# Ordering of the ScalarE and VectorE reads of the picked-token PSUM tile in a hand-synchronised GNN plus routed-attention kernel

A Trainium2 kernel in raw Bass, reviewed for correctness before it was run.

## The reference

~~~python
import numpy as np
import jax
import jax.numpy as jnp
def _softmax(x, axis=-1):
    return jax.nn.softmax(x, axis=axis)
def _gelu(x):
    return jax.nn.gelu(x, approximate=True)
def _silu(x):
    return jax.nn.silu(x)
def _sigmoid(x):
    return jax.nn.sigmoid(x)
def _layernorm(x, axis=-1, eps=1e-05):
    m = jnp.mean(x, axis=axis, keepdims=True)
    v = jnp.var(x, axis=axis, keepdims=True)
    return (x - m) / jnp.sqrt(v + eps)
def _scatter_add(tgt, idx, src, axis=0):
    return tgt.at[idx].add(src)
def _segment_sum(src, seg, n):
    return jax.ops.segment_sum(src, seg, n)
kernel_name = 'mk_adj_ffn_d1_adj_r2_6334aa'
def setup_inputs(seed: int=0):
    np.random.seed(seed)
    _w = jnp.asarray
    def _rec_inputs():
        import jax
        import jax.numpy as jnp
        _gk = jax.random.key(seed)
        x = -0.0002422 + 1 * jax.random.normal(jax.random.fold_in(_gk, 1), (32, 256, 512), jnp.float32)
        _w = (1.0 + jnp.arange(256, dtype=jnp.float32)) ** (-0.5)
        _w = _w / _w.mean()
        _pij = jnp.clip(0.03125 * _w[:, None] * _w[None, :], 0.0, 1.0)
        _a = jax.random.uniform(jax.random.fold_in(_gk, 2), (32, 256, 256)) < _pij
        adj = _a.astype(jnp.int32)
        return (x, adj)
    x, adj = _rec_inputs()
    def _L0_gnn_setup():
        import jax, jax.numpy as jnp
        import numpy as np
        IN_DIM = 512
        OUT_DIM = 512
        BATCH = 128
        NUM_OBJS = 100
        key = jax.random.key(seed)
        k1, k2, k3, k4, k5 = jax.random.split(key, 5)
        stdv = 1.0 / np.sqrt(OUT_DIM)
        feature = jax.random.normal(k1, (BATCH, NUM_OBJS, IN_DIM), dtype=jnp.float32)
        graph = jax.random.randint(k2, (BATCH, NUM_OBJS, NUM_OBJS), 0, 2, dtype=jnp.int32)
        weight = jax.random.uniform(k3, (IN_DIM, OUT_DIM), dtype=jnp.float32, minval=-stdv, maxval=stdv)
        wq = jax.random.uniform(k4, (IN_DIM, OUT_DIM), dtype=jnp.float32, minval=-stdv, maxval=stdv)
        wk = jax.random.uniform(k5, (IN_DIM, OUT_DIM), dtype=jnp.float32, minval=-stdv, maxval=stdv)
        return {'feature': feature, 'graph': graph, 'weight': weight, 'wq': wq, 'wk': wk}
    _L0_gnn_all = _L0_gnn_setup()
    _L0_gnn_in = {k: v for k, v in _L0_gnn_all.items() if k in ('weight', 'wq', 'wk')}
    del _L0_gnn_all
    def _L0_ffn_setup():
        import jax, jax.numpy as jnp
        import numpy as np
        CAPACITY_FACTOR = 0.5
        NUM_HEADS = 16
        key = jax.random.key(seed)
        ks = jax.random.split(key, 6)
        B, N, D = (4, 2048, 512)
        s = 1.0 / np.sqrt(D)
        return {'token_inputs': jax.random.normal(ks[0], (B, N, D), jnp.float32), 'Wg': jax.random.normal(ks[1], (D, 1), jnp.float32) * s, 'Wq': jax.random.normal(ks[2], (D, D), jnp.float32) * s, 'Wk': jax.random.normal(ks[3], (D, D), jnp.float32) * s, 'Wv': jax.random.normal(ks[4], (D, D), jnp.float32) * s, 'Wo': jax.random.normal(ks[5], (D, D), jnp.float32) * s}
    _L0_ffn_all = _L0_ffn_setup()
    _L0_ffn_in = {k: v for k, v in _L0_ffn_all.items() if k in ('Wg', 'Wq', 'Wk', 'Wv', 'Wo')}
    del _L0_ffn_all
    return {'x': x, 'adj': adj, 'L0_gnn_weight': _L0_gnn_in['weight'], 'L0_gnn_wq': _L0_gnn_in['wq'], 'L0_gnn_wk': _L0_gnn_in['wk'], 'L0_ffn_Wg': _L0_ffn_in['Wg'], 'L0_ffn_Wq': _L0_ffn_in['Wq'], 'L0_ffn_Wk': _L0_ffn_in['Wk'], 'L0_ffn_Wv': _L0_ffn_in['Wv'], 'L0_ffn_Wo': _L0_ffn_in['Wo']}
def reference(x, adj, L0_gnn_weight, L0_gnn_wq, L0_gnn_wk, L0_ffn_Wg, L0_ffn_Wq, L0_ffn_Wk, L0_ffn_Wv, L0_ffn_Wo):
    import jax
    import jax.numpy as jnp
    def _L0_gnn_ref(feature, graph, weight, wq, wk):
        import jax, jax.numpy as jnp
        import numpy as np
        IN_DIM = 512
        OUT_DIM = 512
        BATCH = 128
        NUM_OBJS = 100
        output = jnp.einsum('bni,io->bno', feature, weight)
        q = jnp.einsum('bni,io->bno', feature, wq)
        k = jnp.einsum('bni,io->bno', feature, wk)
        alpha = jnp.einsum('bno,bmo->bnm', q, k)
        alpha = jnp.maximum(alpha, 0.0) * (graph != 0).astype(alpha.dtype)
        alpha = jax.nn.softmax(alpha, axis=1)
        return jnp.einsum('bnm,bmo->bno', alpha, output)
    def _L0_ffn_ref(token_inputs, Wg, Wq, Wk, Wv, Wo):
        import jax, jax.numpy as jnp
        import numpy as np
        CAPACITY_FACTOR = 0.5
        NUM_HEADS = 16
        B, N, D = token_inputs.shape
        C = int(N * CAPACITY_FACTOR)
        H = NUM_HEADS
        dh = D // H
        gate = jax.nn.sigmoid((token_inputs @ Wg)[..., 0])
        _, idx = jax.lax.top_k(gate, C)
        attn_in = jnp.take_along_axis(token_inputs, idx[..., None], axis=1)
        q = (attn_in @ Wq).reshape(B, C, H, dh)
        k = (attn_in @ Wk).reshape(B, C, H, dh)
        v = (attn_in @ Wv).reshape(B, C, H, dh)
        scores = jnp.einsum('bqhd,bkhd->bhqk', q, k) / jnp.sqrt(jnp.float32(dh))
        attn = jax.nn.softmax(scores, axis=-1)
        o = jnp.einsum('bhqk,bkhd->bqhd', attn, v).reshape(B, C, D) @ Wo
        gate_sel = jnp.take_along_axis(gate, idx, axis=1)
        out = jnp.zeros_like(token_inputs)
        out = out.at[jnp.arange(B)[:, None], idx].set(o * gate_sel[..., None])
        return out
    x = x + _L0_gnn_ref(_layernorm(x, axis=-1), adj, L0_gnn_weight, L0_gnn_wq, L0_gnn_wk)
    x = x + _L0_ffn_ref(_layernorm(x, axis=-1), L0_ffn_Wg, L0_ffn_Wq, L0_ffn_Wk, L0_ffn_Wv, L0_ffn_Wo)
    return x
_drawn_inputs = setup_inputs
def setup_inputs(seed=0):
    import zlib
    import numpy as np
    out = dict(_drawn_inputs(seed))
    spreads = {}
    factors = {}
    for name, (base, spread) in spreads.items():
        noise = np.random.default_rng([zlib.crc32(name.encode()), seed]).standard_normal(out[name].shape)
        drawn = base * np.exp(spread * noise) if base else spread * noise
        out[name] = jnp.asarray(drawn.astype(out[name].dtype))
    for name, factor in factors.items():
        out[name] = (out[name] * factor).astype(out[name].dtype)
    return out
~~~

## The kernel before

This version failed with a data race:

~~~text
PsumBankConflict: PSUM bank conflict (core 0): Activation READ(bank2) and the earlier DVE READ(bank2) both use PSUM bank 2, partitions 0-31, and nothing orders them: the earlier instruction is DVE instruction #84 and engine Activation is only synchronized with DVE instructions through #83. Two engines may not access one 2048-byte PSUM bank within the same 32-partition quadrant at the same time, reads included and whether or not their bytes overlap (here partitions 0-127 on DVE and 0-127 on Activation): the bank is one single-ported RAM per partition and the hardware does not arbitrate. On trn2 the NEFF runs to completion and NRT reports TRAINIUM_NC_ERROR_TYPE_PSUM_COLLISION (NRT_EXEC_COMPLETED_WITH_ERR, code 1004), a colliding read can return corrupted data and a colliding Activation or DVE write is mostly dropped; measured for every pairing of a PE write, an Activation read or write and a DVE read or write in one block, clean across quadrants and across banks. Order the two with a semaphore wait, or put them on different banks. (neuron-cc's scheduler fences such pairs, in a pass concourse does not run; Tile serializes the accesses to each PSUM bank.)
[cut]
~~~

Parts that the change does not touch are left out, as marked.

~~~python
import math
from contextlib import ExitStack
import concourse.bass as bass
from concourse import mybir
def gnn_then_routed_attention(nc, x, adj_t, gnn_w, gnn_wq_t, gnn_wk_t, gate_w, wq, wk, wv, wo, out):
    fp32, fp16, i32 = mybir.dt.float32, mybir.dt.float16, mybir.dt.int32
    ALU, ACT, AX = mybir.AluOpType, mybir.ActivationFunctionType, mybir.AxisListType
    BATCHES, TOKENS, DIM = x.shape
    P = 128
    TC = TOKENS // P
    KC = DIM // P
    PICKED = TOKENS // 2
    HEADS = 16
    DH = DIM // HEADS
    GROUPS = P // DH
    EPS = 1e-5
    TINY = 2.0 ** -126
    FOLD = 2.0 ** -15
    assert PICKED == P and TC == 2 and KC == 4 and GROUPS == KC
    ctx = ExitStack()
    with ctx:
        def sb(name, shape, dt=fp32):
            return ctx.enter_context(nc.sbuf_tensor(name, shape, dt))
        def sem(name):
            return ctx.enter_context(nc.semaphore(name))
        def pair(name, shape):
            return [sb(f"{name}_hi", shape, fp16), sb(f"{name}_lo", shape, fp16)]
        NW = 7
        W_SLOTS = 5
# ... lines 30 to 101 left out
        banks = [ctx.enter_context(nc.psum_tensor(f"bank{i}", [P, DIM], fp32)) for i in range(8)]
        S, B = banks[:4], banks[4:]
# ... lines 104 to 175 left out
        gate_out_ready = sem("gate_out_ready")
        picked_psum = sem("picked_psum")
        picked_id_ready = sem("picked_id_ready")
        pick32_ready = sem("pick32_ready")
        picked_row_ready = sem("picked_row_ready")
# ... lines 181 to 218 left out
        WGROUPS = [(0, 2), (2, 3), (3, 6), (6, NW)]
# ... lines 220 to 280 left out
            pool.memset(eps[:, :], EPS).then_inc(consts_zeroed, 1)
            pool.memset(ident[:, :], 0.0).then_inc(consts_zeroed, 1)
            pool.memset(tie[:, :, :], 0.0).then_inc(consts_zeroed, 1)
            pool.memset(first_row[:, :], 0).then_inc(consts_zeroed, 1)
            pool.memset(batch_rows[:, :], TOKENS).then_inc(consts_zeroed, 1)
            pool.wait_ge(consts_zeroed, 6)
            pool.affine_select(out=ident[:, :], in_=ident[:, :], compare_op=ALU.not_equal, fill=1.0, base=0,
                               pattern=[[-1, P]], channel_multiplier=1).then_inc(consts_ready, 1)
            pool.memset(ones[:, :], 1.0).then_inc(consts_ready, 1)
            pool.iota(rank_row[:, :], pattern=[[1, P]], base=0, channel_multiplier=0,
                      allow_small_or_imprecise_dtypes=True).then_inc(consts_ready, 1)
            pool.affine_select(out=tie[:, :, :], in_=tie[:, :, :], compare_op=ALU.is_ge, fill=-TINY, base=0,
                               pattern=[[-P, TC], [1, TOKENS]], channel_multiplier=-1)\
                .then_inc(consts_ready, 1)
            pool.iota(z_id[:, :, 1], pattern=[[P, TC]], base=0, channel_multiplier=1,
                      allow_small_or_imprecise_dtypes=True).then_inc(consts_ready, 1)
            def inverse_std(n, b, moments_ready, var_ready, rstd_ready):
                pool.wait_ge(moments_ready, b * TC + TC)
                pool.tensor_tensor(var_eps[n][:, :], moments[n][:, :, 1], eps[:, :], ALU.add)\
                    .then_inc(var_ready, 1)
                pool.wait_ge(var_ready, b + 1)
                pool.tensor_tensor(rstd[n][:, :], var_eps[n][:, :], half_neg[:, :], ALU.pow)\
                    .then_inc(rstd_ready, 1)
            def weight_low(i):
                pool.wait_ge(w_hi_ready, min(i + 1, NW))
                pool.tensor_tensor(w_split[i][1][:, :, :].rearrange("p k n -> p (k n)"), w_raw[:, i % W_SLOTS, :],
                                   w_split[i][0][:, :, :].rearrange("p k n -> p (k n)"), ALU.subtract)\
                    .then_inc(w_low_by_pool, 1)
            inverse_std(0, 0, moments1_ready, var1_ready, rstd1_ready)
            weight_low(2)
            def period(t, half, par, gnn, attn, tail, nxt):
                if tail:
                    for i in range(2):
                        pool.wait_ge(o_sum_ready, (t - 2) * 2 + i + 1)
                        pool.tensor_tensor(
                            o_norm[:, 8 * i:8 * i + 8, :], o_sum[:, 8 * i:8 * i + 8, :],
                            o_rec[:, 8 * i:8 * i + 8].unsqueeze(2).to_broadcast([P, 8, DH]),
                            ALU.mult).then_inc(o_norm_ready, 1)
                if attn:
                    inverse_std(1, t - 1, moments2_ready, var2_ready, rstd2_ready)
                    for c in range(TC):
                        pool.wait_ge(xn2_hi_ready, (t - 1) * TC + c + 1)
                        pool.tensor_tensor(xn2_s[1][:, c, :], xn2[:, c, :], xn2_s[0][:, c, :], ALU.subtract)\
                            .then_inc(xn2_lo_ready, 1)
                if second(t):
                    weight_low(4)
                if tail:
                    buf, before = slot(half, par, 2)
                    if not (isinstance(t, int) and t < 4):
                        pool.wait_ge(gated_added[buf], before * 16)
                    pool.wait_ge(gated_ready, t - 2 + 1)
                    pool.wait_ge(out_stored[buf], before * 16 + 16)
                    pool.tensor_tensor(picked_row[buf][:, :], picked_id[buf][:, :], first_row[:, :], ALU.add)\
                        .then_inc(picked_row_ready, 1)
                    pool.drain()
                    pool.indirect_dma_start(out_rows, bass.IndirectOffsetOnAxis(
                        ap=picked_row[buf][:, :].bitcast(mybir.dt.uint32), axis=0), gated[buf][:, :], None,
                        compute_op=ALU.add).then_inc(gated_added[buf], 16)
                    pool.tensor_tensor(first_row[:, :], first_row[:, :], batch_rows[:, :], ALU.add)\
                        .then_inc(picked_row_ready, 1)
                if nxt:
                    inverse_std(0, t + 1, moments1_ready, var1_ready, rstd1_ready)
                if second(t):
                    weight_low(5)
                    pool.wait_ge(w_hi_ready, NW)
                    pool.tensor_scalar(w_raw[:, 6 % W_SLOTS, :], w_raw[:, 6 % W_SLOTS, :], w_scale[:, 6:7], None,
                                       ALU.mult).then_inc(w_scaled_by_pool, 1)
                    pool.wait_ge(w_scaled_by_pool, 1)
                    weight_low(6)
            periods(pool, period)
        @block.scalar
        def _(act):
            def high(dst, src, psum_sem, count, done, scale=1.0):
                act.wait_ge(psum_sem, count)
                act.activation(dst, src, ACT.Copy, scale=scale).then_inc(done, 1)
            def weight_high(i, k0, k1):
                act.activation(w_split[i][0][:, k0:k1, :].rearrange("p k n -> p (k n)"),
                               w_raw[:, i % W_SLOTS, k0 * DIM:k1 * DIM],
                               ACT.Copy, scale=w_scale[:, i:i + 1]).then_inc(w_hi_ready, 1)
            def scale_weight(i, g):
                act.wait_ge(w_scale_ready, g + 1)
                act.activation(w_raw[:, i % W_SLOTS, :], w_raw[:, i % W_SLOTS, :], ACT.Copy,
                               scale=w_scale[:, i:i + 1]).then_inc(w_scaled_ready, 1)
            def scaled_weight_high(i):
                act.wait_ge(w_scaled_ready, max(1, i - 2))
                act.activation(w_split[i][0][:, :, :].rearrange("p k n -> p (k n)"), w_raw[:, i % W_SLOTS, :],
                               ACT.Copy).then_inc(w_hi_ready, 1)
            def gnn_qk_high(k):
                high(gnn_qk[0][:, k, :], S[k][:, :], qk_psum, k + 1, qk_hi_ready, scale=FOLD)
            act.wait_ge(w_scale_ready, 1)
            weight_high(0, 0, KC // 2)
            weight_high(0, KC // 2, KC)
            gnn_qk_high(0)
            for i in range(2):
                high(xn_t[0][0][:, 2 * i:2 * i + 2, :].rearrange("p k n -> p (k n)"), ps_xt[i][:, :],
                     xt_psum, i + 1, xt_hi_ready)
            for k in range(1, KC):
                gnn_qk_high(k)
            scale_weight(2, 1)
            scaled_weight_high(2)
            def period(t, half, par, gnn, attn, tail, nxt):
                g, a, f = t, t - 1, t - 2
                if tail:
                    for i in range(2):
                        act.wait_ge(o_psum, f * 2 + i + 1)
                        act.activation(o_cross[:, 8 * i:8 * i + 8, :],
                                       ps_o[i][:, :].rearrange("p (h s d) -> p h s d", s=2, d=DH)[:, :, 1, :],
                                       ACT.Copy).then_inc(o_cross_ready, 1)
                    high(o_t[0][:, :, :].rearrange("p k n -> p (k n)"), ps_ot[:, :], ot_psum, f + 1, ot_hi_ready)
                def xqk_high(i):
                    high(xqk_t[0][:, 2 * i:2 * i + 2, :].rearrange("p k n -> p (k n)"), ps_xqk[i][:, :],
                         xqk_psum, g * 2 + i + 1, xqk_hi_ready)
                if gnn:
                    xqk_high(0)
                if second(t):
                    act.wait_ge(w_scale_ready, 3)
                    weight_high(3, 0, KC)
                    xqk_high(1)
                if attn:
                    for c in range(TC):
                        act.wait_ge(xn2_ready, a * TC + c + 1)
                        act.activation(xn2_s[0][:, c, :], xn2[:, c, :], ACT.Copy).then_inc(xn2_hi_ready, 1)
                if second(t):
                    scale_weight(4, 2)
                    scaled_weight_high(4)
                if tail:
                    buf_f, half_f = slot(half, par, 2)
                    act.wait_ge(proj_psum, f + 1)
                    if not (isinstance(t, int) and t < 4):
                        act.wait_ge(gated_added[buf_f], half_f * 16)
                    act.activation(gated[buf_f][:, :], ps_proj[:, :], ACT.Copy, scale=gate_out[buf_f][:, 0:1])\
                        .then_inc(gated_ready, 1)
                if gnn and not second(t):
                    xqk_high(1)
                if attn:
                    act.wait_ge(picked_psum, a + 1)
                    act.activation(z_exp[:, :], ps_picked[:, 0:1], ACT.Exp, scale=-1.0).then_inc(z_exp_ready, 1)
                    high(sel_t[0][:, :, :].rearrange("p k n -> p (k n)"), ps_sel[0][:, :],
                         sel_psum, a * 2 + 1, sel_hi_ready)
                if second(t):
                    scale_weight(5, 2)
                    scaled_weight_high(5)
                if attn:
                    high(q_t[0][:, :, :].rearrange("p k n -> p (k n)"), ps_q[:, :], q_psum, a + 1, q_hi_ready)
                    high(k_t[0][:, :, :].rearrange("p k n -> p (k n)"), ps_k[:, :], k_psum, a + 1, k_hi_ready)
                def xt_high():
                    for i in range(2):
                        high(xn_t[1 - par][0][:, 2 * i:2 * i + 2, :].rearrange("p k n -> p (k n)"), ps_xt[i][:, :],
                             xt_psum, (g + 1) * 2 + i + 1, xt_hi_ready)
                if nxt and not first(t):
                    xt_high()
                if gnn:
                    act.wait_ge(al_bias_ready, g + 1)
                    for c in range(TC):
                        act.activation(al_exp[:, c, :], al_relu[:, c, :], ACT.Exp, bias=al_bias[:, c:c + 1],
                                       scale=unscale_alpha, accum_out=al_sum[:, c:c + 1]).then_inc(al_exp_ready, 1)
                def exponentials(i):
                    act.wait_ge(s_bias_ready, a * GROUPS + i + 1)
                    for j in range(KC):
                        h = 4 * i + j
                        head = GROUPS * j + i
                        last = act.activation(e[:, i, j, :], ps_scores[i][:, j * P:j * P + P], ACT.Exp,
                                              bias=s_bias[:, h:h + 1], scale=unscale_scores,
                                              accum_out=e_sum[:, head:head + 1])
                    last.then_inc(e_ready, 1)
                if second(t):
                    act.wait_ge(w_scale_ready, 4)
                    weight_high(6, 0, KC)
                if attn:
                    exponentials(0)
                    exponentials(1)
                    exponentials(2)
                    exponentials(3)
                if gnn:
                    high(y[0][:, 1, :], ps_y[1][:, :], y_psum, g * TC + 2, y1_hi_ready)
                if first(t):
                    xt_high()
                if attn:
                    for i in range(GROUPS):
                        high(e_t[0][:, i, :, :].rearrange("p k n -> p (k n)"), ps_et[i][:, :],
                             et_psum, a * GROUPS + i + 1, et_hi_ready)
            periods(act, period)
        @block.vector
        def _(dve):
            def low(dst, src, hi, hi_sem, count, done, scale=None):
                dve.wait_ge(hi_sem, count)
                if scale is None:
                    ins = dve.tensor_tensor(dst, src, hi, ALU.subtract)
                else:
                    ins = dve.scalar_tensor_tensor(out=dst, in0=src, scalar=scale, in1=hi,
                                                   op0=ALU.mult, op1=ALU.subtract)
                ins.then_inc(done, 1)
            def weight_maximum(i):
                dve.wait_ge(w_loaded[i], 16)
                dve.tensor_reduce(w_max[:, i:i + 1], w_raw[:, i % W_SLOTS, :], AX.X, ALU.max,
                                  apply_absolute_value=True).then_inc(w_max_ready, 1)
            def weight_tops(g):
                lo, up = WGROUPS[g]
                n = up - lo
                dve.wait_ge(w_top_psum, g + 1)
                dve.tensor_reduce(w_top[0:n, g:g + 1], ps_bound[g][0:n, 0:P], AX.X, ALU.max)\
                    .then_inc(w_top_ready, 1)
                dve.wait_ge(w_top_ready, g + 1)
                dve.tensor_scalar(w_diag[0:n, g, 0:n], ident[0:n, 0:n], w_top[0:n, g:g + 1], None, ALU.mult)\
                    .then_inc(w_diag_ready, 1)
            def weight_scales(g):
                lo, up = WGROUPS[g]
                n = up - lo
                dve.wait_ge(w_bound_psum, g + 1)
                dve.tensor_scalar(w_bound[:, lo:up], ps_bound[g][:, P:P + n], 1e-30, None, ALU.max)\
                    .then_inc(w_bound_ready, 1)
                dve.wait_ge(w_bound_ready, g + 1)
                dve.tensor_scalar(w_pow[:, lo:up].bitcast(i32), w_bound[:, lo:up].bitcast(i32), 0x7F800000, None,
                                  ALU.bitwise_and).then_inc(w_pow_ready, 1)
                dve.wait_ge(w_pow_ready, g + 1)
                dve.reciprocal(w_rec[:, lo:up], w_pow[:, lo:up]).then_inc(w_rec_ready, 1)
                dve.wait_ge(w_rec_ready, g + 1)
                dve.tensor_scalar(w_scale[:, lo:up], w_rec[:, lo:up], 32.0, None, ALU.mult)\
                    .then_inc(w_scale_ready, 1)
            def weight_low(i, hi_sem, count, k0=0, k1=KC):
                low(w_split[i][1][:, k0:k1, :].rearrange("p k n -> p (k n)"),
                    w_raw[:, i % W_SLOTS, k0 * DIM:k1 * DIM],
                    w_split[i][0][:, k0:k1, :].rearrange("p k n -> p (k n)"), hi_sem, count, w_lo_ready,
                    scale=w_scale[:, i:i + 1])
            def gnn_qk_low(k):
                low(gnn_qk[1][:, k, :], S[k][:, :], gnn_qk[0][:, k, :], qk_hi_ready, k + 1, qk_lo_ready, scale=FOLD)
            def statistics_of(n, c, src, stats_ready):
                dve.bn_stats(stats[n][:, c, :], src[:, c, :]).then_inc(stats_ready, 1)
            def moments_of(n, moments_ready):
                dve.drain()
                for c in range(TC):
                    dve.bn_aggr(moments[n][:, c, :], stats[n][:, c, :]).then_inc(moments_ready, 1)
            def normalise(n, dst, src, b, rstd_ready, done):
                dve.wait_ge(rstd_ready, b + 1)
                for c in range(TC):
                    dve.tensor_scalar(dst[:, c, :], src[:, c, :], moments[n][:, c, 0:1], rstd[n][:, c:c + 1],
                                      ALU.subtract, ALU.mult).then_inc(done, 1)
            def xt_low(b, buf):
                for i in range(2):
                    low(xn_t[buf][1][:, 2 * i:2 * i + 2, :].rearrange("p k n -> p (k n)"), ps_xt[i][:, :],
                        xn_t[buf][0][:, 2 * i:2 * i + 2, :].rearrange("p k n -> p (k n)"),
                        xt_hi_ready, b * 2 + i + 1, xt_lo_ready)
            dve.wait_ge(consts_ready, 5)
            weight_maximum(0)
            weight_maximum(1)
            weight_tops(0)
            weight_scales(0)
            dve.wait_ge(w_scale_ready, 1)
            for k in range(0, KC, 2):
                dve.tensor_scalar(w_split[1][0][:, k:k + 2, :].rearrange("p k n -> p (k n)"),
                                  w_raw[:, 1, k * DIM:(k + 2) * DIM],
                                  w_scale[:, 1:2], None, ALU.mult).then_inc(w1_hi_ready, 1)
            dve.scalar_tensor_tensor(out=unscale[:, 1:2], in0=w_pow[:, 0:1], scalar=1.0 / (1024.0 * FOLD),
                                     in1=w_pow[:, 1:2], op0=ALU.mult, op1=ALU.mult).then_inc(unscale_ready, 1)
            dve.wait_ge(x_loaded[0], 16)
            for c in range(TC):
                statistics_of(0, c, x_in[0], stats1_ready)
            moments_of(0, moments1_ready)
            weight_low(0, w_hi_ready, 2)
            weight_low(1, w1_hi_ready, 2)
            normalise(0, xn, x_in[0], 0, rstd1_ready, xn_ready)
            weight_maximum(2)
            weight_tops(1)
            gnn_qk_low(0)
            xt_low(0, 0)
            weight_scales(1)
            for k in range(1, KC):
                gnn_qk_low(k)
            dve.wait_ge(w_scale_ready, 2)
            dve.tensor_scalar(unscale[:, 2:3], w_pow[:, 2:3], 1.0 / 32.0, None, ALU.mult).then_inc(unscale_ready, 1)
            weight_maximum(3)
            def period(t, half, par, gnn, attn, tail, nxt):
# ... lines 553 to 612 left out
                if attn:
                    dve.wait_ge(picked_psum, a + 1)
                    dve.tensor_scalar(picked_id[buf_a][:, :], ps_picked[:, 1:2], float(TOKENS - 1), None, ALU.min)\
                        .then_inc(picked_id_ready, 1)
                    dve.wait_ge(z_exp_ready, a + 1)
                    dve.tensor_scalar(z_den[:, :], z_exp[:, :], 1.0, None, ALU.add).then_inc(z_den_ready, 1)
# ... lines 619 to 724 left out
        def _(pe):
            PASSES = ((0, 0), (0, 1), (1, 0))
# ... lines 727 to 746 left out
                        for c in range(TC):
                            at = (k % 2) * TOKENS + c * P
                            last = pe.transpose(ps_xt[i][:, at:at + P], xn[:, c, k * P:k * P + P], ident[:, :])
                    last.then_inc(xt_psum, 1)
            pe.wait_ge(consts_ready, 5)
            pe.wait_ge(w_max_ready, 2)
            weight_rows(0)
            weight_bounds(0)
            def gnn_qk_product(k, passes):
                return product(S[k][:, :], KC, lambda p, o: w_split[0][p][:, o, k * P:k * P + P],
                               lambda p, o: w_split[1][p][:, o, :], passes)
            for o in range(KC):
                pe.wait_ge(w_hi_ready, o // 2 + 1)
                pe.wait_ge(w1_hi_ready, o // 2 + 1)
                for k in range(KC):
                    pe.matmul(S[k][:, :], w_split[0][0][:, o, k * P:k * P + P], w_split[1][0][:, o, :],
                              start=(o == 0), stop=False)
            pe.wait_ge(w_lo_ready, 2)
            for k in range(KC):
                gnn_qk_product(k, range(1, 3)).then_inc(qk_psum, 1)
                if k == 0:
                    transpose_x(0)
                    pe.wait_ge(w_max_ready, 3)
                    weight_rows(1)
                if k == 1:
                    weight_bounds(1)
            pe.wait_ge(qk_hi_ready, KC)
            pe.wait_ge(qk_lo_ready, 1)
            def head_scores(tiles, groups):
                for j in tiles:
                    for n, (l, r) in enumerate(PASSES):
                        for i in groups:
                            rows = slice(i * DH, i * DH + DH)
                            last = pe.matmul(ps_scores[i][:, j * P:j * P + P], q_t[l][rows, j, :], k_t[r][rows, j, :],
                                             start=(n == 0), stop=(n == 2))
                return last
            def project(passes):
                return product(ps_proj[:, :], KC, lambda p, k: o_t[p][:, k, :],
                               lambda p, k: w_split[6][p][:, k, :], passes)
            def period(t, half, par, gnn, attn, tail, nxt):
                g, a, f = t, t - 1, t - 2
                x_t = xn_t[par]
                def xqk(j, passes=range(3)):
                    return product(ps_xqk[j // 2][:, (j % 2) * TOKENS:(j % 2 + 1) * TOKENS], KC,
                                   lambda p, k: gnn_qk[p][:, k, j * P:j * P + P], lambda p, k: x_t[p][:, k, :],
                                   passes)
                def scores_t(m):
                    return product(ps_alpha[:, m * TOKENS:(m + 1) * TOKENS], KC,
                                   lambda p, k: x_t[p][:, k, m * P:m * P + P], lambda p, k: xqk_t[p][:, k, :])
                if gnn:
                    pe.wait_ge(xt_lo_ready, g * 2 + 2)
                    if first(t):
                        xqk(0, range(2))
                        pe.wait_ge(qk_lo_ready, KC)
                        xqk(0, (2,))
                    else:
                        xqk(0)
                    if second(t):
                        weight_bounds(2)
                if gnn:
                    xqk(1, range(2))
                if tail:
                    pe.wait_ge(o_norm_ready, f * 2 + 2)
                    for k in range(KC):
                        last = pe.transpose(ps_ot[:, k * P:k * P + P],
                                            o_norm[:, :, :].rearrange("p h d -> p (h d)")[:, k * P:k * P + P],
                                            ident[:, :])
                    last.then_inc(ot_psum, 1)
                if gnn:
                    xqk(1, (2,)).then_inc(xqk_psum, 1)
                    xqk(2)
                if tail:
                    pe.wait_ge(ot_hi_ready, f + 1)
                    project(range(2))
                if second(t):
                    xqk(3).then_inc(xqk_psum, 1)
                if attn:
                    pe.wait_ge(z_ready, a * TC + TC)
                    for c in range(TC):
                        last = pe.transpose(ps_z[:, c * P:c * P + P], z_id[:, c, 0:1].to_broadcast([P, P]), ident[:, :])
                    last.then_inc(z_psum, 1)
                if gnn and not second(t):
                    xqk(3, range(1))
                if tail:
                    pe.wait_ge(ot_lo_ready, f + 1)
                    project((2,)).then_inc(proj_psum, 1)
                if gnn and not second(t):
                    xqk(3, range(1, 3)).then_inc(xqk_psum, 1)
                if second(t):
                    pe.wait_ge(xqk_lo_ready, g * 2 + 2)
                    scores_t(0)
                def pick_part(p):
                    for k in range(KC):
                        for c in range(TC):
                            last = pe.matmul(ps_sel[p][:, k * P:k * P + P], xn2_s[p][:, c, k * P:k * P + P],
                                             pick[:, c, :], start=(c == 0), stop=(c == TC - 1))
                    last.then_inc(sel_psum, 1)
                if attn:
                    pe.wait_ge(pick_ready, a * TC + TC)
                    pe.wait_ge(pick32_ready, a * TC + TC)
                    for c in range(TC):
                        last = pe.matmul(ps_picked, pick32[:, c, :], z_id[:, c, :], start=(c == 0),
                                         stop=(c == TC - 1))
                    last.then_inc(picked_psum, 1)
                    pe.wait_ge(xn2_hi_ready, a * TC + TC)
                    pick_part(0)
                    pe.wait_ge(xn2_lo_ready, a * TC + TC)
                    pick_part(1)
                if tail:
                    pe.wait_ge(gated_ready, f + 1)
                if gnn and not second(t):
                    pe.wait_ge(xqk_lo_ready, g * 2 + 2)
                    scores_t(0)
                if second(t):
                    scores_t(1).then_inc(alpha_psum, 1)
                if attn:
                    pe.wait_ge(sel_hi_ready, a + 1)
                    pe.wait_ge(sel_lo_ready, a + 1)
                    for w, ps, done in ((3, ps_q, q_psum), (4, ps_k, k_psum)):
                        if second(t) and w == 3:
                            pe.wait_ge(w_lo_ready, 3)
                        if second(t) and w == 4:
                            pe.wait_ge(w_low_by_pool, 2)
                        for j in range(KC):
                            last = product(ps[:, j * P:j * P + P], KC, lambda p, k: w_split[w][p][:, k, j * P:j * P + P],
                                           lambda p, k: sel_t[p][:, k, :])
                        last.then_inc(done, 1)
                if gnn and not second(t):
                    scores_t(1).then_inc(alpha_psum, 1)
                if nxt and not first(t):
                    transpose_x(g + 1)
                if attn:
                    pe.wait_ge(q_lo_ready, a + 1)
                    pe.wait_ge(k_lo_ready, a + 1)
                    pe.wait_ge(z_exp_ready, a + 1)
                    pe.wait_ge(picked_id_ready, a + 1)
                    if second(t):
                        pe.wait_ge(w_max_ready, NW)
                        weight_rows(3)
                    head_scores(range(2), range(GROUPS - 1))
                    if gnn:
                        pe.wait_ge(al_masked_ready, g + 1)
                    head_scores(range(2), (GROUPS - 1,))
                    last = head_scores(range(2, KC), range(GROUPS))
                    last.then_inc(scores_psum, 1)
                    if second(t):
                        weight_bounds(3)
                    if nxt:
                        pe.wait_ge(xt_lo_ready, (g + 1) * 2 + 1)
                    if second(t):
                        pe.wait_ge(w_low_by_pool, 3)
                    product(ps_v[:, :], KC, lambda p, k: sel_t[p][:, k, :], lambda p, k: w_split[5][p][:, k, :])\
                        .then_inc(v_psum, 1)
                if gnn:
                    if second(t):
                        pe.wait_ge(w_bound_ready, 4)
                    if first(t):
                        pe.wait_ge(w_low_by_pool, 1)
                    if nxt and not first(t):
                        pe.wait_ge(xt_lo_ready, (g + 1) * 2 + 2)
                    for m in range(TC):
                        product(ps_y[m][:, :], KC, lambda p, k: x_t[p][:, k, m * P:m * P + P],
                                lambda p, k: w_split[2][p][:, k, :]).then_inc(y_psum, 1)
                    if first(t):
                        pe.wait_ge(y_lo_ready, 1)
                        transpose_x(g + 1)
                if attn:
                    for i in range(GROUPS):
                        pe.wait_ge(e_ready, a * GROUPS + i + 1)
                        for j in range(KC):
                            last = pe.transpose(ps_et[i][:, j * P:j * P + P], e[:, i, j, :], ident[:, :])
                        last.then_inc(et_psum, 1)
                if gnn:
                    pe.wait_ge(y_lo_ready, g * TC + TC)
                    pe.wait_ge(alpha_lo_ready, g * TC + TC)
                    if first(t):
                        pe.wait_ge(xt_lo_ready, (g + 1) * 2 + 2)
                    for c in range(TC):
                        product(ps_msg[c][:, :], TC, lambda p, m: alpha[p][:, m, c * P:c * P + P],
                                lambda p, m: y[p][:, m, :]).then_inc(msg_psum, 1)
                if first(t):
                    pe.wait_ge(w_max_ready, 6)
                    weight_rows(2)
                if attn:
                    pe.wait_ge(et_lo_ready, a * GROUPS + GROUPS)
                    pe.wait_ge(v_lo_ready, a + 1)
                    for i in range(2):
                        for h in range(8 * i, 8 * i + 8):
                            at = (h - 8 * i) * 2 * DH
                            pe.matmul(ps_o[i][:, at:at + 2 * DH], e_t[0][:, h % GROUPS, h // GROUPS, :],
                                      v[:, h, :, :].rearrange("p s d -> p (s d)"), start=True, stop=False)
                            last = pe.matmul(ps_o[i][:, at:at + DH], e_t[1][:, h % GROUPS, h // GROUPS, :],
                                             v[:, h, 0, :], start=False, stop=True)
                        last.then_inc(o_psum, 1)
                if second(t):
                    pe.wait_ge(w_low_by_pool, 4)
            periods(pe, period)
_NAMES = ["x", "adj_t", "gnn_w", "gnn_wq_t", "gnn_wk_t", "gate_w", "wq", "wk", "wv", "wo"]
def kernel(x, adj, L0_gnn_weight, L0_gnn_wq, L0_gnn_wk, L0_ffn_Wg, L0_ffn_Wq, L0_ffn_Wk, L0_ffn_Wv, L0_ffn_Wo):
    import numpy as _np
    import concourse.bacc as _bacc
    from concourse import mybir as _mybir
    from concourse.bass_utils import run_bass_kernel_spmd as _run
    given = [
        _np.asarray(x), _np.asarray(adj).transpose(0, 2, 1), _np.asarray(L0_gnn_weight),
        _np.asarray(L0_gnn_wq).T, _np.asarray(L0_gnn_wk).T, _np.asarray(L0_ffn_Wg).reshape(-1),
        _np.asarray(L0_ffn_Wq), _np.asarray(L0_ffn_Wk), _np.asarray(L0_ffn_Wv), _np.asarray(L0_ffn_Wo),
    ]
    nc = _bacc.Bacc("TRN2", target_bir_lowering=False, num_devices=1)
    arrays, args = {}, []
    for name, a in zip(_NAMES, given):
        a = _np.ascontiguousarray(a)
        arrays[f"in_{name}"] = a
        args.append(nc.dram_tensor(f"in_{name}", a.shape, _mybir.dt.from_np(a.dtype), kind="ExternalInput").ap())
    args.append(nc.dram_tensor("out_0", given[0].shape, _mybir.dt.float32, kind="ExternalOutput").ap())
    gnn_then_routed_attention(nc, *args)
    result = _run(nc, [arrays], core_ids=[0])
    return result.results[0]["out_0"]
~~~

## The change

The picked gate logits and token ids arrive in one small PSUM tile, `ps_picked`. VectorE reads the id column and ScalarE reads the logit column for the sigmoid. The change makes ScalarE start its exponential only after VectorE has finished its read, by waiting on `picked_id_ready` in place of `picked_psum`. TensorE then needs only `z_exp_ready` before it reuses the bank for the head scores, because that semaphore now stands for both reads.

~~~diff
--- before.py
+++ after.py
@@ -412,9 +412,9 @@
                         .then_inc(gated_ready, 1)
                 if gnn and not second(t):
                     xqk_high(1)
                 if attn:
-                    act.wait_ge(picked_psum, a + 1)
+                    act.wait_ge(picked_id_ready, a + 1)
                     act.activation(z_exp[:, :], ps_picked[:, 0:1], ACT.Exp, scale=-1.0).then_inc(z_exp_ready, 1)
                     high(sel_t[0][:, :, :].rearrange("p k n -> p (k n)"), ps_sel[0][:, :],
                          sel_psum, a * 2 + 1, sel_hi_ready)
                 if second(t):
@@ -878,9 +878,8 @@
                 if attn:
                     pe.wait_ge(q_lo_ready, a + 1)
                     pe.wait_ge(k_lo_ready, a + 1)
                     pe.wait_ge(z_exp_ready, a + 1)
-                    pe.wait_ge(picked_id_ready, a + 1)
                     if second(t):
                         pe.wait_ge(w_max_ready, NW)
                         weight_rows(3)
                     head_scores(range(2), range(GROUPS - 1))
~~~

## The check

The check is the build for the chip, then a run in the instruction-level simulator with its race detector on. The run must end, and the outputs must be finite and agree with the reference within bounds. The ways it can end:

A. it passes
B. a data race: two accesses to the same memory (SBUF, PSUM or DRAM) that nothing orders, a PSUM bank conflict among them
C. a semaphore race: a wait that different increments can meet, or an increment or clear that is not ordered with a wait and can change what the wait sees
D. deadlock or hang: instructions wait on each other for ever, whether the build finds the cycle, the simulator stops, or the run times out
E. NaN or inf turns up in an output or on the way
F. wrong values: finite, but they differ from the reference by more than the check allows
G. a read of memory that was never written or still holds another tile's data, or an access out of bounds
H. the build refuses the kernel: no space, an operand or instruction that the hardware rules do not allow, or a check of the builder such as low-precision accumulation
I. the chip stops the program with an error

## The review, before the run

**The reported conflict.** `ps_picked` is written by PE in `pe.matmul(ps_picked, pick32[:, c, :], ...)` and signalled by `picked_psum`. DVE reads column 1 into `picked_id[buf_a]`, and ACT reads column 0 into `z_exp`. Both engines used to start from `picked_psum`. The PSUM page of the Trainium skill says that two engines on one bank and quadrant collide, reads included.

The message fits this pair. ACT knew DVE through #83, which is what `pick32_ready` passing through PE would give, and #84 is the next DVE instruction, `picked_id`. A rough count agrees: about 35 DVE instructions precede the periods, and `picked_id` in period 1 lands near the mid-eighties.

**The new order.** DVE `picked_id` increments `picked_id_ready`. ACT runs `act.wait_ge(picked_id_ready, a + 1)` before `z_exp`. DVE's wait on `picked_psum` means ACT is also behind PE's write. The two reads are serialised.

**The dropped PE wait.** PE keeps `pe.wait_ge(z_exp_ready, a + 1)` before `weight_rows(3)` and `head_scores`. `z_exp_ready` reaches a+1 only after ACT passed `picked_id_ready` >= a+1. PE's reuse of bank 2 is therefore behind both reads. The detector follows such chains, since ACT knew DVE #83 only through PE.

**Counts.** DVE increments `picked_id_ready` once per attention period, so after batch a it holds a+1. It reaches 32 over the run. ACT waits for a+1 in every attention period. The visible code has one producer for it and no clear.

**Deadlock.** The new edge makes ACT depend on DVE.
- DVE issues `picked_id` before its own `dve.wait_ge(z_exp_ready, a + 1)`, so those two lines form no cycle.
- DVE work up to `pick32` already had to finish before `picked_psum`, which ACT awaited before. Only instructions between `pick32` and `picked_id` could add a cycle. In period 1 the #83/#84 evidence leaves none: the message has DVE's read as the earlier one, so that read did not wait for ACT's exponential.
- In other periods a conditional `xqk` low could sit there. It needs `xqk_high(1)`, which ACT issues before `z_exp`.
- A `sel` low on DVE that waited on `sel_hi_ready` before `picked_id` would deadlock, because ACT issues `sel` high after `z_exp`. Had such a wait come first, `sel_hi_ready` would have ordered the reads, and the old error could not have appeared.

**Other users of the picked id.** Pool reads `picked_id[buf]` after `gated_ready`. ACT issues `gated` for batch f one period after its `z_exp` for f, so the data is visible. The buffer is rewritten two batches later. DVE first needs `rstd2_ready`, which Pool produces after the earlier `picked_row` and its `pool.drain()`. That is safe.

**Other ACT and DVE pairs on a bank.**
- The `high`/`low` pairs for xt, xqk, q, k, et and ot: `low` waits on the `hi` semaphore. Safe where shown.
- `ps_scores`: ACT waits `s_bias_ready`, which names DVE's work on the maxima. Safe if that increment follows the PSUM read.
- `ps_y`: ACT takes bank index 1. DVE's share is in omitted lines.
- `ps_o`: ACT reads the cross half and increments `o_cross_ready`. The DVE sum is in omitted lines and should wait on it.
- `ps_proj`: only ACT is seen reading it, and PE waits `gated_ready` before later writes.

**Numerics and reads.** No arithmetic changes. `z_exp` reads the same column with the same scale. The fp16 high/low splits and the fp32 pick product are untouched. No allocation, shape or operand rule is affected.

**Least trust.** The earlier run stopped in the first attention period, so everything after that point, including the first tail period, has not been exercised with this code. The omitted bank aliases and the omitted DVE tail could hide a second bank conflict. The visible lines show a consistent handover discipline, and the changed pair was its one visible exception.

Chances: A 0.74, B 0.12, C 0.01, D 0.04, E 0.01, F 0.05, G 0.01, H 0.01, I 0.01.

Forecast: A

## The result

The version passed the check.

## Why

**The two reads of `ps_picked`.** The race report names an Activation read and an earlier DVE read, both of PSUM bank 2. It says Activation was synchronised with DVE only through #83, while the earlier read was #84. In the old code DVE read `ps_picked[:, 1:2]` and ACT read `ps_picked[:, 0:1]`, each after a wait on `picked_psum`. That semaphore orders both reads behind PE, and neither behind the other.

The report does not name the instructions. The diff touches only waits around this pair, and with it the check passes, so the evidence points to this pair.

ACT now runs `act.wait_ge(picked_id_ready, a + 1)` before the exponential. The DVE read itself raises that semaphore, through `.then_inc(picked_id_ready, 1)`. The Trainium skill's PSUM page says an increment attached to an engine instruction fires on its completion, so the reads cannot overlap.

**PE's product before ACT's read.** ACT no longer waits on `picked_psum` here. The order survives because DVE does `dve.wait_ge(picked_psum, a + 1)` before its read. PE's last matmul comes before DVE's read, and DVE's read before ACT's.

**PE's later writes.** PE dropped its wait on `picked_id_ready` and kept `pe.wait_ge(z_exp_ready, a + 1)`. The exponential raises `z_exp_ready` only after ACT has passed the wait on `picked_id_ready`, so the kept wait covers both reads. Dropping the other of the two would have left ACT's read uncovered by this pair of waits (not run).

**Pool's use of `picked_id`.** Pool adds `picked_id[buf]` after waiting for `gated_ready`. ACT issues `gated` for batch f in a later period than its exponential for f. ACT has therefore already passed `picked_id_ready` at f + 1. Removing the PE wait took nothing from this path.

**Counts.** In the visible code DVE increments `picked_id_ready` once per attention period, and there are 32 batches. After batch a it holds a + 1, the value ACT awaits. A wait for `a` would be met at once for batch 0, and ACT could then read the tile before PE wrote it (not run).

**No cycle.** In DVE's code the read of column 1 and its increment come first, and `dve.wait_ge(z_exp_ready, a + 1)` comes after. In ACT's code the wait on `picked_id_ready` comes first, and the exponential that raises `z_exp_ready` comes after. On these lines DVE reaches its increment without needing ACT's exponential, ACT then proceeds, and DVE's later wait is met. DVE's lines just before its read are left out; the pass shows that they close no cycle. Had the DVE read stood after its wait on `z_exp_ready`, DVE would have waited for ACT's exponential while ACT waited for DVE's read (not run).

**What stays open.** The bank aliases and much of DVE's period are left out above, so which later PE write lands on bank 2 cannot be shown. The pass covers those parts without explaining them. Nothing shows whether the kernel also passes with the PE wait left in, although that wait could only add order. The cost of running the two reads one after the other is not shown either.

## On a chip

No chip run is shown. The Trainium skill's PSUM page says the hardware does not arbitrate such a collision, so on a chip the result depends on the semaphore order seen in the code and checked by the simulator's race detector. Timing, and how closely the chip's `Exp` matches the simulator's, are left open by anything shown here.

## The review in hindsight

The review was right. The deciding step was following the dropped PE wait through the kept one: "`z_exp_ready` reaches a+1 only after ACT passed `picked_id_ready` >= a+1." With the observation that DVE issues its read "before its own `dve.wait_ge(z_exp_ready, a + 1)`", that closes the race on this tile and rules out a direct cycle between these visible lines. DVE's omitted lines before the read are covered by the pass.

One real flaw is the rough count of instruction numbers. "`picked_id` in period 1 lands near the mid-eighties" cannot be counted, because DVE's lines in the period before that read are left out. Only the 35 or so instructions before the periods can be counted.

The statement that the earlier run "stopped in the first attention period" and the deadlock remark that "the #83/#84 evidence leaves none" both lean on that placing. The pass does not contradict them and does not prove them. The firmer ground was the identity of the two reads and the order of the lines on each engine.

## What to carry to other kernels

When two engines read different columns of one PSUM tile, a shared wait on the producer does not order the readers. Make the second reader wait on a semaphore raised by the first reader's own instruction. When that handover lets a downstream wait be removed, check that the wait kept belongs to the last reader in the chain. Then check in the first reader's code that no wait ahead of its increment needs, directly or through another engine, the second reader's read of that tile or anything that the second reader's engine issues after it.
